# A change to a kernel

A Trainium2 kernel in raw Bass. Each change is traced through the code before it is run; then its result is given, and at the end why.

## The inputs

From the reference program:

~~~python
kernel_name = 'mk_prb_d2_jaxref_r4_60d1b3'
~~~

The reference program's inputs, by name, type and shape:

~~~text
L0_attn_x: float32 [2, 2048, 256]
L0_attn_W_z: float32 [256, 256]
L0_attn_W_params: float32 [96, 256]
L0_attn_conv_w: float32 [256, 1, 4]
L0_attn_W_dt: float32 [256, 64]
L0_attn_b_dt: float32 [256]
L0_attn_A_log: float32 [256, 16]
L0_attn_D: float32 [256]
L0_attn_W_out: float32 [256, 256]
L0_ffn_controller: float32 [256, 16, 4]
L0_ffn_f1: float32 [256, 16, 4, 64]
L0_ffn_f2: float32 [16, 4, 64, 256]
L0_ffn_bias: float32 [16, 4, 64]
L1_attn_fw_Win: float32 [256, 1024]
L1_attn_fw_convw: float32 [512, 4]
L1_attn_fw_convb: float32 [512]
L1_attn_fw_Wx: float32 [512, 48]
L1_attn_fw_Wdt: float32 [16, 512]
L1_attn_fw_bdt: float32 [512]
L1_attn_fw_Alog: float32 [512, 16]
L1_attn_fw_D: float32 [512]
L1_attn_fw_Wout: float32 [512, 256]
L1_attn_bw_Win: float32 [256, 1024]
L1_attn_bw_convw: float32 [512, 4]
L1_attn_bw_convb: float32 [512]
L1_attn_bw_Wx: float32 [512, 48]
L1_attn_bw_Wdt: float32 [16, 512]
L1_attn_bw_bdt: float32 [512]
L1_attn_bw_Alog: float32 [512, 16]
L1_attn_bw_D: float32 [512]
L1_attn_bw_Wout: float32 [512, 256]
L1_attn_fwn_w: float32 [256]
L1_attn_fwn_b: float32 [256]
L1_attn_fin_w: float32 [256]
L1_attn_fin_b: float32 [256]
L1_attn_ff_W1: float32 [256, 512]
L1_attn_ff_b1: float32 [512]
L1_attn_ff_W2: float32 [512, 256]
L1_attn_ff_b2: float32 [256]
L1_ffn_W_exp: float32 [256, 1024]
L1_ffn_b_exp: float32 [1024]
L1_ffn_up_weights: float32 [10, 512, 2, 2]
L1_ffn_up_bias: float32 [1024]
L1_ffn_down_weights: float32 [10, 512, 2, 2]
L1_ffn_W_con: float32 [1024, 256]
L1_ffn_b_con: float32 [256]
L1_ffn_down_bias: float32 [256]
~~~

## The kernel

This version passes the check below. Parts that the changes do not touch are left out, as marked.

~~~python
from contextlib import ExitStack
import concourse.bass as bass
from concourse import mybir
ALU = mybir.AluOpType
ACT = mybir.ActivationFunctionType
F32 = mybir.dt.float32
BF16 = mybir.dt.bfloat16
AX = mybir.AxisListType
P = 128
E = 256
C = E // P
B = 2
L = 2048
T = B * L
TT = 512
TC = 1024
NS = 16
KC = 4
PAD = KC - 1
# ... lines 20 to 23 left out
EPS = 1e-5
ds = bass.ds
class Mem:
    used = []
    def __init__(self, nc, ctx, tag):
        self.nc, self.ctx, self.tag = nc, ctx, tag
    def sb(self, name, shape, dt=F32):
        return self.ctx.enter_context(self.nc.sbuf_tensor(f"{self.tag}_{name}", shape, dt))
    def ps(self, name, shape, dt=F32):
        return self.ctx.enter_context(self.nc.psum_tensor(f"{self.tag}_{name}", shape, dt))
    def sem(self, name):
        Mem.used.append(self.nc.alloc_semaphore(name=f"{self.tag}_{name}"))
        return Mem.used[-1]
# ... lines 37 to 39 left out
    Mem.used = []
# ... lines 41 to 43 left out
        zeroed, step = m.sem("zeroed"), m.sem("step")
        block = ctx.enter_context(nc.Block())
        @block.vector
        def _(dve):
            dve.memset(k.mean[:], 1.0 / E)
            dve.memset(k.xn[:, :, :, 0:PAD], 0.0)
            dve.memset(k.xn[:, :, :, PAD + L:LP], 0.0).then_inc(zeroed, 1)
        @block.gpsimd
        def _(pool):
            pool.memset(k.ident[:], 0.0).then_inc(step, 1)
            pool.wait_ge(step, 1)
            pool.affine_select(out=k.ident[:], in_=k.ident[:], compare_op=ALU.not_equal, fill=1.0,
                               base=0, pattern=[[-1, P]], channel_multiplier=1).then_inc(step, 1)
# ... lines 57 to 62 left out
def layernorm(nc, k, src, load=None, save=None, before=None):
    with ExitStack() as ctx:
        m = Mem(nc, ctx, "ln" if load is not None else "ln1")
        stat, var = m.ps("mean", [P, 2, TT]), m.ps("var", [P, 2, TT])
        sq = m.sb("sq", [P, 2, C, TT])
        logv, r0, r2, ra, rstd = (m.sb(n, [P, 2, TT]) for n in ("logv", "r0", "r2", "ra", "rstd"))
        half_mean = m.sb("half_mean", [P, P])
        epst = m.sb("eps", [P, 1])
        PB = L // TT
        set_up, mean_ready, centred = m.sem("set_up"), m.sem("mean_ready"), m.sem("centred")
        squared, var_ready, root, root_ready = m.sem("squared"), m.sem("var_ready"), m.sem("root"), m.sem("root_ready")
        logged, newton, normed, saved = m.sem("logged"), m.sem("newton"), m.sem("normed"), m.sem("saved")
        loaded = [m.sem(f"loaded{q}") for q in range(PB)] if load is not None else None
        if before is not None:
            before.place(m)
        block = ctx.enter_context(nc.Block())
# ... lines 79 to 96 left out
        def _(sp):
            if load is not None:
                def body(b):
                    for q in range(PB):
                        sp.wait_ge(centred, b * (q + 2) + 1)
                        sp.dma_start(src[:, :, ds(b * L + q * TT, TT)],
                                     load.rearrange("(c p) t -> p c t", p=P)[:, :, ds(b * L + q * TT, TT)]
                                     ).then_inc(loaded[q], 16)
                over_batches(sp, body)
            if before is not None:
                def body(b):
                    for q in range(PB):
                        before.load(sp, b * PB + q, b * (PB // 2) + q // 2, q % 2)
                over_batches(sp, body)
        @block.gpsimd
        def _(pool):
            pool.sem_inc(normed, 2)
            def body(b):
                for q in range(PB):
                    i = b * PB + q
                    if save is not None:
                        pool.wait_ge(before.added, 2 + (i + 1))
                        pool.dma_start(save.rearrange("(c p) t -> p c t", p=P)[:, :, ds(b * L + q * TT, TT)],
                                       src[:, :, ds(b * L + q * TT, TT)]).then_inc(saved, 16)
                    pool.wait_ge(newton, 4 + 2 * i + 2)
                    for c in range(C):
                        xs = k.xn[:, c, b, ds(PAD + q * TT, TT)]
                        ins = pool.tensor_tensor(xs, xs, rstd[:, q % 2, :], ALU.mult)
                    ins.then_inc(normed, 1)
            over_batches(pool, body)
            if save is not None:
                pool.wait_ge(saved, 16 * B * PB)
# ... lines 129 to 189 left out
                def centre(q):
                    i = b * PB + q
                    dve.wait_ge(mean_ready, i + 1)
                    for c in range(C):
                        ins = dve.scalar_tensor_tensor(
                            out=k.xn[:, c, b, ds(PAD + q * TT, TT)], in0=src[:, c, ds(b * L + q * TT, TT)], scalar=-0.5,
                            in1=stat[:, q % 2, :], op0=ALU.mult, op1=ALU.add)
                    ins.then_inc(centred, 1)
# ... lines 198 to 213 left out
        banks = m.ps("banks", [P, 8, TT])
        self.banks = banks
# ... lines 216 to 263 left out
        ea, neg_a, mask, keep = (m.sb(n, [P, C * NS]) for n in ("ea", "neg_a", "mask", "keep"))
        den, rec, reff, rsum = (m.sb(n, [P, C * NS]) for n in ("den", "rec", "reff", "rsum"))
        rsum_t = m.sb("rsum_t", [NS, C, P])
        one = m.sb("one", [P, 1])
# ... lines 268 to 278 left out
        banks = r.banks
# ... lines 280 to 298 left out
        block = ctx.enter_context(nc.Block())
        def part(x, g, first=0):
# ... lines 301 to 645 left out
def experts0(nc, k, acc):
    GS, SL, F = 16, 64, 64
# ... lines 648 to 650 left out
    EG = 8
    NE = SL // EG
    KEPT = 4
# ... lines 654 to 656 left out
        perm_t = Mem(nc, keep, "exp").sb("perm_t", [P, T])
# ... lines 658 to 671 left out
            banks = m.ps("banks", [P, 8, TT])
# ... lines 673 to 681 left out
            def _(sp):
                ctl = a["controller"].rearrange("(c p) m -> p c m", p=P)
                for dst, src in ((ctrl[:, :, 0:SL], ctl), (ctrl[:, :, SL:P], ctl), (bias[:], a["bias"]),
                                 (tie[:], a["tie"])):
                    sp.dma_start(dst, src).then_inc(loaded, 16)
                first = a["f1"].rearrange("(c p) (e s) f -> p c e s f", p=P, s=EG)
                second = a["f2"].rearrange("(e q two) f d -> (two f) e q d", e=NE, two=2)
                for n in range(B * NE):
                    e, j = n % NE, n % 2
                    if n >= 2:
                        sp.wait_ge(in_ready, n - 1)
                    sp.dma_start(f1[:, j], first[:, :, e]).then_inc(f1_loaded[j], 16)
                    if n >= 2:
                        sp.wait_ge(fill_ready, 2 * (n - 1))
                    sp.dma_start(f2[:, j], second[:, e]).then_inc(f2_loaded[j], 16)
            @block.gpsimd
            def _(pool):
                for n in range(B * NE):
                    b, e = n // NE, n % NE
                    for h in range(2):
                        r = (2 * n + h) % KEPT
                        pool.wait_ge(act_kept, 2 * n + h + 1)
                        pool.wait_ge(dve_kept, 2 * n + h + 1)
                        pool.dma_start(z[b, :, e * EG + h * 4:e * EG + h * 4 + 4, :], inter[:, r]).then_inc(stored[r], 16)
                for r in range(KEPT):
                    pool.wait_ge(stored[r], 16 * (2 * B * NE // KEPT))
# ... lines 708 to 788 left out
                def relu(n):
                    j = n % 2
                    dve.wait_ge(in_ready, n + 1)
                    if n >= 2:
                        dve.wait_ge(fill_ready, 2 * (n - 1))
                    at = n % NE * (EG // 2)
                    dve.tensor_tensor(inner[:, j], hidden[j].rearrange("p (s g) -> p s g", g=P),
                                      bias[:, at:at + EG // 2].unsqueeze(2).broadcast_to([P, EG // 2, P]),
                                      ALU.add).then_inc(biased, 1)
                    dve.wait_ge(biased, n + 1)
                    dve.tensor_scalar(inner[:, j], inner[:, j], 0.0, None, ALU.max).then_inc(inner_ready, 1)
# ... lines 800 to 914 left out
        self.acc, self.perm_t, self.z, self.ident = acc, perm_t, z, ident
# ... lines 916 to 981 left out
def mixer1(nc, k):
# ... lines 983 to 987 left out
    SLOTS, HR = 4, 3
# ... lines 989 to 1014 left out
    with ExitStack() as ctx:
# ... lines 1016 to 1021 left out
        centre = m.sb("centre", [P, 2, P])
        wsum = m.sb("wsum", [P, MB])
        one, eps, zero = m.sb("one", [P, 1]), m.sb("eps", [P, 1]), m.sb("zero", [P, PAD])
# ... lines 1025 to 1036 left out
        res, sq = m.sb("res", [P, 2, C, TT]), m.sb("sq", [P, C, TT])
        yf = lin.rearrange("p (c t) -> p c t", c=C)
        logv, r0 = (m.sb(n, [P, TT]) for n in ("logv", "r0"))
        mid = sq[0:32, 0, :].bitcast(BF16)
        banks = m.ps("banks", [P, 8, TT])
# ... lines 1042 to 1055 left out
        stored, yf_loaded = [m.sem(f"stored{j}") for j in range(2)], m.sem("yf_loaded")
        LOADS = 19 * 16
        block = ctx.enter_context(nc.Block())
# ... lines 1059 to 1160 left out
        def _(pool):
            def times_u(p, g, hf):
                pool.wait_ge(soft_done, p * MB + g + 1)
                pool.wait_ge(u_ready, p * MB + g + 1)
                ins = pool.tensor_tensor(half(dtu[:, g, :], hf), half(dt[:, g, :], hf), half(u[:, p % 2, g, :], hf), ALU.mult)
# ... lines 1166 to 1175 left out
            def drives(un, hf):
# ... lines 1177 to 1182 left out
                ins = pool.tensor_tensor(half(side_in[:, 2, :], hf), half(spread[:, i % SLOTS, :], hf),
# ... lines 1184 to 1203 left out
        def _(act):
            def save_state(un):
# ... lines 1206 to 1209 left out
                last = h[:, un % HR, 0:1] if way(p) else h[:, un % HR, TC - 1:TC]
                act.activation(state[:, at:at + 1], last, ACT.Copy)
            def decays(un):
# ... lines 1213 to 1217 left out
                act.activation(drive[un % 2] if pooled(un) else side_in[:, un % 2, :], dt[:, at // NS, :], ACT.Exp,
                               scale=neg_a[:, way(p), at:at + 1]).then_inc(decay_ready, 1)
            def keep_xi(p, g, hf):
                base = 0 if way(p) else PAD
# ... lines 1222 to 1236 left out
            def first_tap(p, g):
                j, key = g % 2, ("xi", p, g, 1)
                act.wait_ge(free[steps.bank(*key)], steps.full(*key))
                if p >= 2:
                    last = ("out", p - 2, 1, 1)
                    act.wait_ge(full[steps.bank(*last)], steps.full(*last))
                x0 = PAD if way(p) else 0
                act.activation(u[:, p % 2, g, :], x[:, j, x0:x0 + TC], ACT.Identity, bias=small[:, way(p), 0, g:g + 1],
                               scale=taps[:, way(p), g, 0:1]).then_inc(tap0, 1)
# ... lines 1246 to 1281 left out
            def soft_in(p, g):
# ... lines 1283 to 1287 left out
                bias = small[:, way(p), 1, g:g + 1]
# ... lines 1289 to 1394 left out
        def _(dve):
            def centre_wout(count):
# ... lines 1397 to 1400 left out
                for g in range(MB):
                    ins = dve.tensor_scalar(wout[:, g, :], wout[:, g, :], wsum[:, g:g + 1], None, ALU.add)
# ... lines 1403 to 1412 left out
            def rest_of(p, hf):
# ... lines 1414 to 1417 left out
                dve.tensor_tensor(half(rest, hf), side_bank(*key)[0:32, :], half(parts[0:32, p % 2, :], hf),
                                  ALU.subtract).then_inc(free[steps.bank(*key)], 1)
            def less_mid(p):
                dve.wait_ge(mid_ready, p + 1)
                dve.tensor_tensor(rest, rest, mid, ALU.subtract).then_inc(rest_less, 1)
            def soft(p, g, part):
                i = p * MB + g
                if part == 0:
                    dve.wait_ge(one_more, i + 1)
                    dve.scalar_tensor_tensor(out=dt[:, g, :], in0=dt[:, g, :], scalar=-1.0, in1=ex, op0=ALU.add,
                                             op1=ALU.subtract).then_inc(soft_step, 1)
                if part == 1:
                    dve.wait_ge(log_done, i + 1)
                    dve.wait_ge(soft_step, 2 * i + 1)
                    dve.tensor_tensor(dtu[:, g, :], dtu[:, g, :], dt[:, g, :], ALU.subtract).then_inc(soft_step, 1)
# ... lines 1433 to 1442 left out
            def near_root(p, hf):
                i, key = 2 * p + hf, ("var", p, hf)
                dve.wait_ge(root_ready, i + 1)
                dve.scalar_tensor_tensor(out=logv[:], in0=side_bank(*key), scalar=EPS, in1=logv[:], op0=ALU.add,
                                         op1=ALU.mult).then_inc(free[steps.bank(*key)], 1)
            def root_of(p, hf):
                key = ("var", p, hf)
                dve.wait_ge(free[steps.bank(*key)], steps.full(*key))
                dve.scalar_tensor_tensor(out=logv[:], in0=logv[:], scalar=-3.0, in1=r0[:], op0=ALU.add,
                                         op1=ALU.mult).then_inc(newton, 1)
            def normed(p, hf, c):
                i = 2 * p + hf
                dve.wait_ge(newton, i + 1)
                dve.wait_ge(res_kept, 2 * i + c + 1)
                ins = dve.scalar_tensor_tensor(out=res[:, hf, c, :], in0=res[:, hf, c, :], scalar=norm_s[:, 0, c:c + 1],
                                               in1=logv[:], op0=ALU.mult, op1=ALU.mult)
                if way(p):
                    ins.then_inc(scaled, 1)
                elif c == C - 1:
                    ins.then_inc(y_out, 1)
            def joined(p, hf, c):
# ... lines 1464 to 1466 left out
                dve.wait_ge(scaled, 2 * i + c + 1)
                dve.wait_ge(yf_loaded, 16 * (i + 1))
                ins = dve.scalar_tensor_tensor(out=res[:, hf, c, :], in0=res[:, hf, c, :], scalar=norm_s[:, 1, c:c + 1],
                                               in1=yf[:, c, :], op0=ALU.add, op1=ALU.add)
                if c == C - 1:
                    ins.then_inc(y_out, 1)
# ... lines 1473 to 1513 left out
            dve.wait_ge(loaded, LOADS)
# ... lines 1515 to 1528 left out
            def scans(un):
# ... lines 1530 to 1539 left out
                step = slice(None, None, -1) if way(p) else slice(None)
# ... lines 1541 to 1550 left out
        def _(pe):
# ... lines 1552 to 1587 left out
            def project(p, c, hf, part):
                bank = into("out", p, c, hf) if part == 0 else side_bank("out", p, c, hf)
                if part == 0:
                    pe.wait_ge(gated, (p + 1) * MB)
                    pe.wait_ge(wout_ready, way(p) + 1)
# ... lines 1593 to 1650 left out
            pe.wait_ge(loaded, LOADS)
            pe.wait_ge(setup, 1)
            for hf in range(2):
                mm = pe.matmul(y_bank[:, hf, :], k.ident[:], win[:, 0, 0:TT], start=True, stop=True)
            mm.then_inc(y_opened, 1)
            for p in range(-1, NP + 1):
                for s in slots(p):
                    un = unit_no(p, 0, s)
                    if un == 0:
                        spread_b(0)
                    if 0 <= un and un + 1 < NU and not pooled(un + 1):
                        spread_b(un + 1)
                    late = un % NS == 2
                    if 2 <= un < NU + 2 and not late:
                        add(un - 2)
                    side(p, s)
                    if 2 <= un < NU + 2 and late:
                        add(un - 2)
H = 1024
# ... lines 1670 to 1722 stand in the diff
                    ins = dve.tensor_copy(swap[:, n, :].rearrange("p (a two s) -> p a two s", two=2, s=s)[:, :, side, :],
# ... lines 1724 to 1963 stand in the diff
    Mem.used = []
    with ExitStack() as ctx:
        m = Mem(nc, ctx, "kept")
        k = Kept()
        k.ident = m.sb("ident", [P, P])
        k.mean = m.sb("mean", [P, P])
        k.sel = m.sb("sel", [96, NS, P], BF16)
        k.xn = m.sb("xn", [P, C, B, LP])
        k.a = a
        k.x1 = nc.dram_tensor("x1_scratch", (E, T), F32, kind="Internal").ap()
        k.yf, k.y = (nc.dram_tensor(n, (E, L + T), F32, kind="Internal").ap() for n in ("fw_scratch", "both_scratch"))
        constants(nc, k)
        with ExitStack() as first:
            acc = Mem(nc, first, "first").sb("acc", [P, C, T])
# ... lines 1978 to 1982 left out
        last(nc, k, out)
def _factors(w, upward):
    import numpy as np
    i = np.arange(H)
    own, cross = [], []
    for stage in range(LANE + ACROSS):
# ... lines 1989 to 1993 left out
        cross.append(leaves if (stage < LANE) == upward else arrives)
    order = list(range(LANE + ACROSS)) if upward else list(range(LANE + ACROSS))[::-1]
    return [np.stack([v[n].reshape(HB, P).T for n in order], axis=1) for v in (own, cross)]
def _laid_out(i):
# ... lines 1998 to 2000 left out
    def cols(name):
        return arr(name).reshape(-1, P).T
    a = {"xT": arr("L0_attn_x").transpose(2, 0, 1).reshape(E, T),
# ... lines 2004 to 2009 left out
    for way in ("fw", "bw"):
# ... lines 2011 to 2036 left out
~~~

## The check

Each version is built for the chip and then run in the instruction-level simulator with its race detector on. The run must end, and the outputs must be finite and agree with the reference within bounds. A version can fail by a data race, a semaphore race, a deadlock, NaN or inf, wrong values, a read of memory that it has not written, or a refusal by the build. The simulator fills memory that was never written with NaN and refuses most reads of bytes that still belong to an earlier tile. The race detector takes semaphore waits and drains, with what follows from them, as order. Queue order serves between TensorE's matmuls and transposes, except in the row-tile case below; on another engine it does not order a compute instruction's write after an earlier compute instruction's read, whatever the distance. It also counts as data races, when nothing orders them, two engines on one PSUM bank and 32-partition quadrant, reads included; two matmuls from different row tiles of one tiling mode into one bank and quadrant; and two Pool instructions in which different Q7 cores both read or both write the same 16 partitions, the cores being counted from each operand's start partition. A wait on an engine's compute instruction covers its earlier compute instructions. Most reads of SBUF or PSUM bytes last written under another tensor's name are refused, padding included.

## Change 1, to the kernel above

~~~diff
--- before.py
+++ after.py
@@ -1670,53 +1670,200 @@
 HB = H // P
 LANE = 7
 ACROSS = 3
-def butterflies(nc, k, up, down, spare, fac, loads):
+def last(nc, k, out):
+    FF = 512
+    FB = FF // P
+    NT = T // TT
+    W = E + 1
+    SLOT_STEPS = (0, 12, 11, 11, 11, 11, 0, 0)
+    a = k.a
     with ExitStack() as ctx:
-        m = Mem(nc, ctx, "fly")
+        m = Mem(nc, ctx, "fin")
+        up, down, spare = (m.sb(n, [P, HB, W]) for n in ("up", "down", "spare"))
+        fac = m.sb("fac", [P, 4, LANE + ACROSS, HB])
         swap, mat = m.sb("swap", [P, LANE, P]), m.sb("mat", [P, 4, P])
-        banks = m.ps("banks", [P, 4, TT])
-        swapped, half, mat_ready = m.sem("swapped"), m.sem("half"), m.sem("mat_ready")
-        turned, kept = m.sem("turned"), m.sem("kept")
-        scaled, crossed, ready = ([m.sem(f"{n}{w}") for w in range(2)] for n in ("scaled", "crossed", "ready"))
-        width = up.shape[2]
-        filled = m.sem("filled")
-        loaded = [m.sem(f"loaded{n}") for n in range(3)]
+        up_b, w_up = m.sb("up_b", [P, HB]), m.sb("w_up", [P, C, H])
+        w1, w2, b1 = m.sb("w1", [P, C, FF]), m.sb("w2", [P, FB, E]), m.sb("b1", [P, FB])
+        vec, add_b = m.sb("vec", [P, 5, C]), m.sb("add_b", [P, C])
+        y, x1 = m.sb("y", [P, 2, C, TT]), m.sb("x1", [P, 2, C, TT])
+        f, g, sq = m.sb("f", [P, FB, TT]), m.sb("g", [P, HB, TT]), m.sb("sq", [P, C, TT])
+        base = m.sb("base", [P, NT, C, TT])
+        logv, r0, ra, rstd = (m.sb(n, [P, TT]) for n in ("logv", "r0", "ra", "rstd"))
+        eps = m.sb("eps", [P, 1])
+        banks = m.ps("banks", [P, 8, TT])
+        (fac_loaded, down_loaded, up_loaded, w1_loaded, w2_loaded, filled, swapped, half, mat_ready, turned, kept, w_turned,
+         w_ready, biased, f_ready, f_kept, ff_ready, summed, mean_ready, centred, squared, var_ready, logged, root_ready,
+         newton, finished, up_ready, g_ready, down_ready, o_ready) = (m.sem(n) for n in (
+             "fac_loaded down_loaded up_loaded w1_loaded w2_loaded filled swapped half mat_ready turned kept w_turned "
+             "w_ready biased f_ready f_kept ff_ready summed mean_ready centred squared var_ready logged root_ready "
+             "newton finished up_ready g_ready down_ready o_ready").split())
+        scaled, crossed = ([m.sem(f"{n}{w}") for w in range(2)] for n in ("scaled", "crossed"))
+        y_loaded, x1_loaded = ([m.sem(f"{n}{j}") for j in range(2)] for n in ("y_loaded", "x1_loaded"))
+        stored = m.sem("stored")
         block = ctx.enter_context(nc.Block())
         way = [(up, 0, LANE, 0), (down, ACROSS, 0, 2)]
+        lane_steps = [(n, j) for n in range(LANE) for j in range(HB)]
+        begun = [sum(SLOT_STEPS[:i]) for i in range(NT + 1)]
+        def marks(i):
+            return [begun[i] + SLOT_STEPS[i] * q // 8 for q in range(9)]
         def buffers(w, n):
             return (way[w][0], spare) if n % 2 == 0 else (spare, way[w][0])
-        def across_act(act, w):
-            for n in range(ACROSS):
-                a, b = buffers(w, n)
-                if n:
-                    act.wait_ge(crossed[w], n * HB)
-                for j in range(HB):
-                    act.activation(b[:, j, :], a[:, j, :], ACT.Copy,
-                                   scale=fac[:, way[w][3], way[w][2] + n, j:j + 1]).then_inc(scaled[w], 1)
-        def across_dve(dve, w):
-            for n in range(ACROSS):
-                a, b = buffers(w, n)
-                stride = 1 << (n if w == 0 else ACROSS - 1 - n)
-                if n:
-                    dve.wait_ge(crossed[w], n * HB)
-                for j in range(HB):
-                    dve.wait_ge(scaled[w], n * HB + j + 1)
-                    dve.scalar_tensor_tensor(out=b[:, j, :], in0=a[:, j ^ stride, :],
-                                             scalar=fac[:, way[w][3] + 1, way[w][2] + n, j:j + 1], in1=b[:, j, :],
-                                             op0=ALU.mult, op1=ALU.add).then_inc(crossed[w], 1)
-            dve.wait_ge(crossed[w], ACROSS * HB)
-            dve.tensor_copy(way[w][0][:], spare[:]).then_inc(ready[w], 1)
+        def token_tile(ap, i, shift):
+            return ap.rearrange("(c p) t -> p c t", p=P)[:, :, shift + i * TT:shift + (i + 1) * TT]
         @block.sync
         def _(sp):
+            def load_y(i):
+                if i >= 2:
+                    sp.wait_ge(summed, i - 1)
+                sp.dma_start(y[:, i % 2], token_tile(k.y, i, L)).then_inc(y_loaded[i % 2], 16)
+            def load_x1(i):
+                if i >= 2:
+                    sp.wait_ge(finished, i - 1)
+                sp.dma_start(x1[:, i % 2], token_tile(k.x1, i, 0)).then_inc(x1_loaded[i % 2], 16)
             sp.wait_ge(filled, 1)
-            for group, signal in zip(loads, loaded):
-                for dst, src in group:
-                    sp.dma_start(dst, src).then_inc(signal, 16)
-            for group, signal in zip(loads, loaded):
-                sp.wait_ge(signal, 16 * len(group))
+            sp.dma_start(w1[:], a["W1"].rearrange("(c p) m -> p c m", p=P)).then_inc(w1_loaded, 16)
+            load_y(0)
+            for dst, src in ((b1[:], a["b1"]), (vec[:], a["vec"]), (up_b[:], a["up_bias"])):
+                sp.dma_start(dst, src).then_inc(w1_loaded, 16)
+            sp.dma_start(fac[:], a["factors"]).then_inc(fac_loaded, 16)
+            sp.dma_start(down[:, :, 0:E], a["W_con"].rearrange("(j p) e -> p j e", p=P)).then_inc(down_loaded, 16)
+            sp.dma_start(w2[:], a["W2"].rearrange("(c p) m -> p c m", p=P)).then_inc(w2_loaded, 16)
+            load_y(1)
+            sp.dma_start(up[:], a["exp"].rearrange("(j p) e -> p j e", p=P)).then_inc(up_loaded, 16)
+            load_x1(0)
+            load_x1(1)
+            for i in range(2, NT):
+                load_y(i)
+                load_x1(i)
+            for i in range(NT):
+                sp.wait_ge(o_ready, i + 1)
+                sp.dma_start(token_tile(out, i, 0), base[:, i]).then_inc(stored, 16)
+            sp.wait_ge(stored, 16 * NT)
+        @block.scalar
+        def _(act):
+            def across(w):
+                for n in range(ACROSS):
+                    src, dst = buffers(w, n)
+                    if n:
+                        act.wait_ge(crossed[w], n * HB)
+                    for j in range(HB):
+                        act.activation(dst[:, j, :], src[:, j, :], ACT.Copy,
+                                       scale=fac[:, way[w][3], way[w][2] + n, j:j + 1]).then_inc(scaled[w], 1)
+            def lanes(first, end):
+                for s in range(first, end):
+                    j = lane_steps[s][1]
+                    for w in range(2):
+                        act.wait_ge(turned, 2 * s + w + 1)
+                        act.activation(way[w][0][:, j, :], banks[:, w, 0:W], ACT.Copy).then_inc(kept, 1)
+            def relu(i, h):
+                act.wait_ge(f_ready, FB * i + h + 1)
+                if i:
+                    act.wait_ge(ff_ready, i)
+                act.activation(f[:, h, :], banks[:, 2 + h % 2, :], ACT.Relu, bias=b1[:, h:h + 1]).then_inc(f_kept, 1)
+            def square(i):
+                act.wait_ge(centred, i + 1)
+                if i:
+                    act.wait_ge(var_ready, i)
+                act.activation(sq[:], base[:, i], ACT.Square).then_inc(squared, 1)
+            def root(i):
+                act.wait_ge(var_ready, i + 1)
+                if i:
+                    act.wait_ge(finished, i)
+                act.activation(logv[:], banks[:, 7, :], ACT.Ln, bias=eps[:, 0:1]).then_inc(logged, 1)
+                act.wait_ge(logged, i + 1)
+                act.activation(r0[:], logv[:], ACT.Exp, scale=-0.5).then_inc(root_ready, 1)
+            act.preload_act_table_set("natural_log_exp_and_others")
+            act.wait_ge(w1_loaded, 64)
+            act.wait_ge(filled, 1)
+            for i in range(NT):
+                if i == NT - 1:
+                    across(0)
+                at = marks(i)
+                for h in range(FB):
+                    relu(i, h)
+                    lanes(at[h], at[h + 1])
+                if i == 0:
+                    act.wait_ge(fac_loaded, 16)
+                    act.wait_ge(down_loaded, 16)
+                    across(1)
+                lanes(at[4], at[5])
+                if i:
+                    square(i - 1)
+                lanes(at[5], at[7])
+                if i:
+                    root(i - 1)
+                lanes(at[7], at[8])
+            square(NT - 1)
+            root(NT - 1)
+            for i in range(NT):
+                for h in range(HB):
+                    act.wait_ge(up_ready, i * HB + h + 1)
+                    if i == 0 and h == 0:
+                        act.wait_ge(biased, 2)
+                    act.activation(g[:, h, :], banks[:, h % 4, :], ACT.Gelu, bias=up_b[:, h:h + 1]).then_inc(g_ready, 1)
         @block.vector
         def _(dve):
-            dve.memset(down[:, :, E:width], 0.0).then_inc(filled, 1)
+            def across(w):
+                for n in range(ACROSS):
+                    src, dst = buffers(w, n)
+                    stride = 1 << (n if w == 0 else ACROSS - 1 - n)
+                    if n:
+                        dve.wait_ge(crossed[w], n * HB)
+                    for j in range(HB):
+                        dve.wait_ge(scaled[w], n * HB + j + 1)
+                        dve.scalar_tensor_tensor(out=dst[:, j, :], in0=src[:, j ^ stride, :],
+                                                 scalar=fac[:, way[w][3] + 1, way[w][2] + n, j:j + 1], in1=dst[:, j, :],
+                                                 op0=ALU.mult, op1=ALU.add).then_inc(crossed[w], 1)
+            def lanes(first, end):
+                for s in range(first, end):
+                    n, j = lane_steps[s]
+                    for w in range(2):
+                        if s >= 2:
+                            dve.wait_ge(turned, 2 * (s - 2) + w + 1)
+                        dve.tensor_scalar(mat[:, (2 * s + w) % 4, :], k.ident[:],
+                                          fac[:, way[w][3], n + way[w][1], j:j + 1], None, ALU.mult).then_inc(half, 1)
+                    for w in range(2):
+                        one = mat[:, (2 * s + w) % 4, :]
+                        dve.wait_ge(half, 2 * s + w + 1)
+                        dve.scalar_tensor_tensor(out=one, in0=swap[:, n if w == 0 else LANE - 1 - n, :],
+                                                 scalar=fac[:, way[w][3] + 1, n + way[w][1], j:j + 1], in1=one,
+                                                 op0=ALU.mult, op1=ALU.add).then_inc(mat_ready, 1)
+            def residual(i):
+                dve.wait_ge(ff_ready, i + 1)
+                dve.wait_ge(y_loaded[i % 2], 16 * (i // 2 + 1))
+                for c in range(C):
+                    ins = dve.scalar_tensor_tensor(out=base[:, i, c, :], in0=banks[:, 4 + c, :], scalar=vec[:, 0, c:c + 1],
+                                                   in1=y[:, i % 2, c, :], op0=ALU.add, op1=ALU.add)
+                ins.then_inc(summed, 1)
+            def centre(i):
+                dve.wait_ge(mean_ready, i + 1)
+                dve.wait_ge(summed, i + 1)
+                for c in range(C):
+                    ins = dve.tensor_tensor(base[:, i, c, :], base[:, i, c, :], banks[:, 6, :], ALU.subtract)
+                ins.then_inc(centred, 1)
+            def finish(i):
+                dve.wait_ge(root_ready, i + 1)
+                dve.scalar_tensor_tensor(out=ra[:], in0=banks[:, 7, :], scalar=EPS, in1=r0[:], op0=ALU.add,
+                                         op1=ALU.mult).then_inc(newton, 1)
+                dve.wait_ge(newton, 5 * i + 1)
+                dve.scalar_tensor_tensor(out=ra[:], in0=ra[:], scalar=-0.5, in1=r0[:], op0=ALU.mult,
+                                         op1=ALU.mult).then_inc(newton, 1)
+                dve.wait_ge(newton, 5 * i + 2)
+                dve.scalar_tensor_tensor(out=rstd[:], in0=ra[:], scalar=1.5, in1=r0[:], op0=ALU.add,
+                                         op1=ALU.mult).then_inc(newton, 1)
+                dve.wait_ge(newton, 5 * i + 3)
+                dve.wait_ge(squared, i + 1)
+                dve.wait_ge(x1_loaded[i % 2], 16 * (i // 2 + 1))
+                for c in range(C):
+                    dve.scalar_tensor_tensor(out=base[:, i, c, :], in0=base[:, i, c, :], scalar=vec[:, 1, c:c + 1],
+                                             in1=rstd[:], op0=ALU.mult, op1=ALU.mult).then_inc(newton, 1)
+                for c in range(C):
+                    dve.wait_ge(newton, 5 * i + 4 + c)
+                    ins = dve.scalar_tensor_tensor(out=base[:, i, c, :], in0=base[:, i, c, :], scalar=add_b[:, c:c + 1],
+                                                   in1=x1[:, i % 2, c, :], op0=ALU.add, op1=ALU.add)
+                ins.then_inc(finished, 1)
+            dve.memset(eps[:], EPS)
+            dve.memset(down[:, :, E:W], 0.0).then_inc(filled, 1)
             for n in range(LANE):
                 s = 1 << n
                 for side in range(2):
@@ -1724,240 +1871,146 @@
                                           k.ident[:].rearrange("p (a two s) -> p a two s", two=2, s=s)[:, :, 1 - side, :])
             ins.then_inc(swapped, 1)
             dve.wait_ge(filled, 1)
-            dve.wait_ge(loaded[0], 16 * len(loads[0]))
-            across_dve(dve, 1)
+            dve.wait_ge(w1_loaded, 64)
+            dve.tensor_tensor(add_b[:], vec[:, 2, :], vec[:, 3, :], ALU.add).then_inc(biased, 1)
+            dve.wait_ge(biased, 1)
+            dve.tensor_tensor(add_b[:], add_b[:], vec[:, 4, :], ALU.add)
+            dve.wait_ge(fac_loaded, 16)
+            dve.wait_ge(down_loaded, 16)
+            across(1)
             dve.wait_ge(swapped, 1)
-            with dve.Fori(0, LANE) as n:
-                for j in range(HB):
-                    i = n * (2 * HB) + 2 * j
-                    for w in range(2):
-                        dve.wait_ge(turned, i + w + 1)
-                        dve.tensor_scalar(mat[:, (2 * j + w) % 4, :], k.ident[:], fac[:, way[w][3], ds(n + way[w][1], 1), j],
-                                          None, ALU.mult).then_inc(half, 1)
-                    for w in range(2):
-                        one = mat[:, (2 * j + w) % 4, :]
-                        sw = n if w == 0 else n * -1 + (LANE - 1)
-                        dve.wait_ge(half, i + w + 1)
-                        dve.scalar_tensor_tensor(out=one, in0=swap[:, ds(sw, 1), :].rearrange("p n q -> p (n q)"),
-                                                 scalar=fac[:, way[w][3] + 1, ds(n + way[w][1], 1), j], in1=one,
-                                                 op0=ALU.mult, op1=ALU.add).then_inc(mat_ready, 1)
-            across_dve(dve, 0)
+            for i in range(NT):
+                at = marks(i)
+                lanes(at[0], at[1])
+                if i >= 2:
+                    finish(i - 2)
+                lanes(at[1], at[4])
+                if i:
+                    centre(i - 1)
+                lanes(at[4], at[7])
+                residual(i)
+                lanes(at[7], at[8])
+                if i == NT - 2:
+                    across(0)
+            dve.wait_ge(crossed[0], ACROSS * HB)
+            dve.tensor_tensor(up_b[:], up_b[:], spare[:, :, E:W].rearrange("p j o -> p (j o)"), ALU.add).then_inc(biased, 1)
+            for n in range(HB * C):
+                dve.wait_ge(w_turned, n + 1)
+                dve.tensor_copy(w_up[:, n % C, n // C * P:(n // C + 1) * P], banks[:, n % 2, 0:P]).then_inc(w_ready, 1)
+                if n == 3:
+                    finish(NT - 2)
+                if n == 7:
+                    centre(NT - 1)
+            finish(NT - 1)
+            for i in range(NT):
+                dve.wait_ge(down_ready, i + 1)
+                dve.wait_ge(finished, i + 1)
+                for c in range(C):
+                    ins = dve.tensor_tensor(base[:, i, c, :], banks[:, 4 + 2 * (i % 2) + c, :], base[:, i, c, :], ALU.add)
+                ins.then_inc(o_ready, 1)
         @block.tensor
         def _(pe):
-            pe.sem_inc(turned, 4)
-            pe.wait_ge(ready[1], 1)
-            pe.wait_ge(loaded[1], 16 * len(loads[1]))
-            with pe.Fori(0, LANE) as n:
-                for j in range(HB):
+            def hidden(i, h):
+                n = FB * i + h
+                if h == 0:
+                    pe.wait_ge(y_loaded[i % 2], 16 * (i // 2 + 1))
+                if n >= 2:
+                    pe.wait_ge(f_kept, n - 1)
+                for c in range(C):
+                    mm = pe.matmul(banks[:, 2 + h % 2, :], w1[:, c, h * P:(h + 1) * P], y[:, i % 2, c, :],
+                                   start=c == 0, stop=c == C - 1)
+                mm.then_inc(f_ready, 1)
+            def feed(i, c):
+                pe.wait_ge(f_kept, FB * (i + 1))
+                if i == 0:
+                    pe.wait_ge(w2_loaded, 16)
+                if i:
+                    pe.wait_ge(summed, i)
+                for h in range(FB):
+                    mm = pe.matmul(banks[:, 4 + c, :], w2[:, h, c * P:(c + 1) * P], f[:, h, :], start=h == 0, stop=h == FB - 1)
+                if c == C - 1:
+                    mm.then_inc(ff_ready, 1)
+            def mean(i):
+                pe.wait_ge(summed, i + 1)
+                if i:
+                    pe.wait_ge(centred, i)
+                for c in range(C):
+                    mm = pe.matmul(banks[:, 6, :], k.mean[:], base[:, i, c, :], start=c == 0, stop=c == C - 1)
+                mm.then_inc(mean_ready, 1)
+            def variance(i):
+                pe.wait_ge(squared, i + 1)
+                if i:
+                    pe.wait_ge(finished, i)
+                for c in range(C):
+                    mm = pe.matmul(banks[:, 7, :], k.mean[:], sq[:, c, :], start=c == 0, stop=c == C - 1)
+                mm.then_inc(var_ready, 1)
+            def lanes(first, end):
+                for s in range(first, end):
+                    n, j = lane_steps[s]
                     for w in range(2):
-                        i = n * (2 * HB) + (2 * j + w)
-                        slot = (2 * j + w) % 4
-                        pe.wait_ge(mat_ready, i + 1)
-                        pe.wait_ge(kept, i + 1)
-                        pe.matmul(banks[:, slot, 0:width], mat[:, slot, :], way[w][0][:, j, :], start=True,
+                        if s == 0:
+                            pe.wait_ge(up_loaded, 16)
+                            pe.wait_ge(crossed[1], ACROSS * HB)
+                        pe.wait_ge(mat_ready, 2 * s + w + 1)
+                        if s:
+                            pe.wait_ge(kept, 2 * (s - 1) + w + 1)
+                        src = spare if w and n == 0 else way[w][0]
+                        pe.matmul(banks[:, w, 0:W], mat[:, (2 * s + w) % 4, :], src[:, j, :], start=True,
                                   stop=True).then_inc(turned, 1)
-        @block.scalar
-        def _(act):
-            act.sem_inc(kept, 4)
-            act.wait_ge(filled, 1)
-            act.wait_ge(loaded[0], 16 * len(loads[0]))
-            across_act(act, 1)
-            with act.Fori(0, LANE) as n:
-                for j in range(HB):
-                    for w in range(2):
-                        i = n * (2 * HB) + (2 * j + w)
-                        act.wait_ge(turned, 4 + (i + 1))
-                        act.activation(way[w][0][:, j, :], banks[:, (2 * j + w) % 4, 0:width], ACT.Copy).then_inc(kept, 1)
-            act.wait_ge(kept, 4 + 2 * LANE * HB)
-            act.wait_ge(ready[1], 1)
-            across_act(act, 0)
-def last(nc, k, out):
-    FF = 512
-    FB = FF // P
-    a = k.a
-    W = E + 1
-    with ExitStack() as keep:
-        mk = Mem(nc, keep, "fin")
-        up, down = mk.sb("up", [P, HB, W]), mk.sb("down", [P, HB, W])
-        up_b, w_up = mk.sb("up_b", [P, HB]), mk.sb("w_up", [P, C, H])
-        w1, w2, b1 = mk.sb("w1", [P, C, FF]), mk.sb("w2", [P, FB, E]), mk.sb("b1", [P, FB])
-        vec = mk.sb("vec", [P, 5, C])
-        add_b = mk.sb("add_b", [P, C])
-        with ExitStack() as ctx:
-            m = Mem(nc, ctx, "fina")
-            spare = m.sb("spare", [P, HB, W])
-            fac = m.sb("fac", [P, 4, LANE + ACROSS, HB])
-            butterflies(nc, k, up, down, spare, fac, [
-                [(fac[:], a["factors"]), (down[:, :, 0:E], a["W_con"].rearrange("(j p) e -> p j e", p=P))],
-                [(up[:], a["exp"].rearrange("(j p) e -> p j e", p=P))],
-                [(up_b[:], a["up_bias"]), (w1[:], a["W1"].rearrange("(c p) m -> p c m", p=P)),
-                 (w2[:], a["W2"].rearrange("(c p) m -> p c m", p=P)), (b1[:], a["b1"]), (vec[:], a["vec"])]])
-        with ExitStack() as ctx:
-            m = Mem(nc, ctx, "finb")
-            y, x1 = m.sb("y", [P, 2, C, TT]), m.sb("x1", [P, 2, C, TT])
-            f, g = m.sb("f", [P, FB, TT]), m.sb("g", [P, HB, TT])
-            res, sq, o = m.sb("res", [P, C, TT]), m.sb("sq", [P, C, TT]), m.sb("o", [P, 2, C, TT])
-            logv, r0, ra, rb, rstd = (m.sb(n, [P, TT]) for n in ("logv", "r0", "ra", "rb", "rstd"))
-            eps = m.sb("eps", [P, 1])
-            banks = m.ps("banks", [P, 8, TT])
-            (turned, w_ready, f_ready, f_kept, ff_ready, summed, up_ready, g_ready, mean_ready, centred, squared, var_ready,
-             logged, root_ready, newton, step, down_ready, o_ready) = (m.sem(n) for n in (
-                 "turned w_ready f_ready f_kept ff_ready summed up_ready g_ready mean_ready centred squared var_ready "
-                 "logged root_ready newton step down_ready o_ready").split())
-            loaded = [m.sem(f"loaded{j}") for j in range(2)]
-            stored = [m.sem(f"stored{j}") for j in range(2)]
-            slot_free = m.sem("slot_free")
-            NT = T // TT
-            STEPS = 8
-            block = ctx.enter_context(nc.Block())
-            @block.sync
-            def _(sp):
-                yd, xd, od = (v.rearrange("(c p) t -> p c t", p=P) for v in (k.y, k.x1, out))
-                with sp.Fori(0, NT // 2) as i2:
-                    for j in range(2):
-                        i = i2 * 2 + j
-                        sp.wait_ge(o_ready, i + 1)
-                        sp.dma_start(y[:, j], yd[:, :, ds(i * TT + L, TT)]).then_inc(loaded[j], 16)
-                        sp.dma_start(x1[:, j], xd[:, :, ds(i * TT, TT)]).then_inc(loaded[j], 16)
-            @block.gpsimd
-            def _(pool):
-                od = out.rearrange("(c p) t -> p c t", p=P)
-                pool.sem_inc(slot_free, 1)
-                with pool.Fori(0, NT // 2) as i2:
-                    for j in range(2):
-                        i = i2 * 2 + j
-                        pool.wait_ge(o_ready, 2 + (i + 1))
-                        pool.dma_start(od[:, :, ds(i * TT, TT)], o[:, j]).then_inc(stored[j], 16)
-                        pool.wait_ge(stored[j], i2 * 16 + 16)
-                        pool.sem_inc(slot_free, 1)
-            @block.tensor
-            def _(pe):
-                for j in range(HB):
-                    for c in range(C):
-                        n = j * C + c
-                        if n >= 4:
-                            pe.wait_ge(w_ready, n - 3)
-                        pe.transpose(banks[:, n % 4, 0:P], up[:, j, c * P:(c + 1) * P], k.ident[:]).then_inc(turned, 1)
-                pe.wait_ge(w_ready, HB * C)
-                with pe.Fori(0, NT // 2) as i2:
-                    for j in range(2):
-                        i = i2 * 2 + j
-                        pe.wait_ge(loaded[j], i2 * 32 + 32)
-                        pe.wait_ge(o_ready, 2 + i)
-                        for h in range(FB):
-                            for c in range(C):
-                                mm = pe.matmul(banks[:, h, :], w1[:, c, h * P:(h + 1) * P], y[:, j, c, :],
-                                               start=c == 0, stop=c == C - 1)
-                            mm.then_inc(f_ready, 1)
-                        for h in range(FB):
-                            pe.wait_ge(f_kept, i * FB + (h + 1))
-                        for c in range(C):
-                            for h in range(FB):
-                                mm = pe.matmul(banks[:, 6 + c, :], w2[:, h, c * P:(c + 1) * P], f[:, h, :],
-                                               start=h == 0, stop=h == FB - 1)
-                        mm.then_inc(ff_ready, 1)
-                        def up_block(h):
-                            if h >= 4:
-                                pe.wait_ge(g_ready, i * HB + (h - 3))
-                            for c in range(C):
-                                mm = pe.matmul(banks[:, h % 4, :], w_up[:, c, h * P:(h + 1) * P],
-                                               xnow(c, i2, j), start=c == 0, stop=c == C - 1)
-                            mm.then_inc(up_ready, 1)
-                        def xnow(c, i2, j):
-                            return k.xn[:, c, :, :].rearrange("p b t -> p (b t)")[
-                                :, ds(i2 * (2 * TT) + (i2 // 2) * (2 * PAD) + (j * TT + PAD), TT)]
-                        for h in range(4):
-                            up_block(h)
-                        pe.wait_ge(summed, i + 1)
-                        for c in range(C):
-                            mm = pe.matmul(banks[:, 6, :], k.mean[:], res[:, c, :], start=c == 0, stop=c == C - 1)
-                        mm.then_inc(mean_ready, 1)
-                        for h in range(4, HB):
-                            up_block(h)
-                        pe.wait_ge(squared, i + 1)
-                        for c in range(C):
-                            mm = pe.matmul(banks[:, 7, :], k.mean[:], sq[:, c, :], start=c == 0, stop=c == C - 1)
-                        mm.then_inc(var_ready, 1)
-                        for h in range(HB):
-                            pe.wait_ge(g_ready, i * HB + (h + 1))
-                            for c in range(C):
-                                mm = pe.matmul(banks[:, 4 + c, :], down[:, h, c * P:(c + 1) * P], g[:, h, :],
-                                               start=h == 0, stop=h == HB - 1)
-                        mm.then_inc(down_ready, 1)
-            @block.scalar
-            def _(act):
-                act.wait_ge(w_ready, HB * C)
-                with act.Fori(0, NT) as i:
-                    for h in range(FB):
-                        act.wait_ge(f_ready, i * FB + (h + 1))
-                        act.activation(f[:, h, :], banks[:, h, :], ACT.Relu, bias=b1[:, h:h + 1]).then_inc(f_kept, 1)
-                    def gelu(h):
-                        act.wait_ge(up_ready, i * HB + (h + 1))
-                        act.activation(g[:, h, :], banks[:, h % 4, :], ACT.Gelu, bias=up_b[:, h:h + 1]).then_inc(g_ready, 1)
-                    for h in range(4):
-                        gelu(h)
-                    act.wait_ge(centred, i + 1)
-                    act.activation(sq[:], res[:], ACT.Square).then_inc(squared, 1)
-                    for h in range(4, HB):
-                        gelu(h)
-                    act.preload_act_table_set("natural_log_exp_and_others")
-                    act.wait_ge(var_ready, i + 1)
-                    act.activation(logv[:], banks[:, 7, :], ACT.Ln, bias=eps[:, 0:1]).then_inc(logged, 1)
-                    act.wait_ge(logged, i + 1)
-                    act.activation(r0[:], logv[:], ACT.Exp, scale=-0.5).then_inc(root_ready, 1)
-            @block.vector
-            def _(dve):
-                dve.memset(eps[:], EPS)
-                for j in range(HB):
-                    for c in range(C):
-                        n = j * C + c
-                        dve.wait_ge(turned, n + 1)
-                        dve.tensor_copy(w_up[:, c, j * P:(j + 1) * P], banks[:, n % 4, 0:P]).then_inc(w_ready, 1)
-                dve.tensor_tensor(up_b[:], up_b[:], up[:, :, E:W].rearrange("p j o -> p (j o)"), ALU.add)
-                dve.tensor_tensor(add_b[:], vec[:, 3, :], vec[:, 4, :], ALU.add).then_inc(o_ready, 2)
-                dve.wait_ge(o_ready, 2)
-                with dve.Fori(0, NT // 2) as i2:
-                    for j in range(2):
-                        i = i2 * 2 + j
-                        dve.wait_ge(ff_ready, i + 1)
-                        dve.wait_ge(loaded[j], i2 * 32 + 32)
-                        for c in range(C):
-                            ins = dve.scalar_tensor_tensor(out=res[:, c, :], in0=banks[:, 6 + c, :], scalar=vec[:, 0, c:c + 1],
-                                                           in1=y[:, j, c, :], op0=ALU.add, op1=ALU.add)
-                        ins.then_inc(summed, 1)
-                        dve.wait_ge(summed, i + 1)
-                        dve.wait_ge(mean_ready, i + 1)
-                        for c in range(C):
-                            ins = dve.tensor_tensor(res[:, c, :], res[:, c, :], banks[:, 6, :], ALU.subtract)
-                        ins.then_inc(centred, 1)
-                        dve.wait_ge(root_ready, i + 1)
-                        dve.scalar_tensor_tensor(out=ra[:], in0=banks[:, 7, :], scalar=EPS, in1=r0[:], op0=ALU.add,
-                                                 op1=ALU.mult).then_inc(newton, 1)
-                        dve.wait_ge(newton, i * 3 + 1)
-                        dve.scalar_tensor_tensor(out=rb[:], in0=ra[:], scalar=-0.5, in1=r0[:], op0=ALU.mult,
-                                                 op1=ALU.mult).then_inc(newton, 1)
-                        dve.wait_ge(newton, i * 3 + 2)
-                        dve.scalar_tensor_tensor(out=rstd[:], in0=rb[:], scalar=1.5, in1=r0[:], op0=ALU.add,
-                                                 op1=ALU.mult).then_inc(newton, 1)
-                        dve.wait_ge(newton, i * 3 + 3)
-                        for c in range(C):
-                            dve.tensor_tensor(res[:, c, :], res[:, c, :], rstd[:], ALU.mult).then_inc(step, 1)
-                        for c in range(C):
-                            dve.wait_ge(step, i * STEPS + (c + 1))
-                            dve.tensor_scalar(res[:, c, :], res[:, c, :], vec[:, 1, c:c + 1], vec[:, 2, c:c + 1],
-                                              ALU.mult, ALU.add).then_inc(step, 1)
-                        for c in range(C):
-                            dve.wait_ge(step, i * STEPS + (3 + c))
-                            dve.tensor_tensor(res[:, c, :], res[:, c, :], x1[:, j, c, :], ALU.add).then_inc(step, 1)
-                        dve.wait_ge(down_ready, i + 1)
-                        dve.wait_ge(slot_free, i + 1)
-                        for c in range(C):
-                            dve.wait_ge(step, i * STEPS + (5 + c))
-                            ins = dve.scalar_tensor_tensor(out=o[:, j, c, :], in0=banks[:, 4 + c, :], scalar=add_b[:, c:c + 1],
-                                                           in1=res[:, c, :], op0=ALU.add, op1=ALU.add)
-                            ins.then_inc(step, 1)
-                        dve.wait_ge(step, i * STEPS + 8)
-                        dve.memset(eps[:], EPS).then_inc(o_ready, 1)
+            def upward(i, h):
+                b, at = i * TT // L, PAD + i * TT % L
+                n = i * HB + h
+                if n >= 4:
+                    pe.wait_ge(g_ready, n - 3)
+                for c in range(C):
+                    mm = pe.matmul(banks[:, h % 4, :], w_up[:, c, h * P:(h + 1) * P], k.xn[:, c, b, at:at + TT],
+                                   start=c == 0, stop=c == C - 1)
+                mm.then_inc(up_ready, 1)
+            def downward(i, h):
+                pe.wait_ge(g_ready, i * HB + h + 1)
+                if i >= 2 and h == 0:
+                    pe.wait_ge(o_ready, i - 1)
+                for c in range(C):
+                    mm = pe.matmul(banks[:, 4 + 2 * (i % 2) + c, :], down[:, h, c * P:(c + 1) * P], g[:, h, :],
+                                   start=h == 0, stop=h == HB - 1)
+                return mm
+            pe.wait_ge(w1_loaded, 64)
+            for i in range(NT):
+                at = marks(i)
+                for h in range(FB):
+                    hidden(i, h)
+                    lanes(at[h], at[h + 1])
+                if i:
+                    mean(i - 1)
+                lanes(at[4], at[5])
+                for c in range(C):
+                    feed(i, c)
+                    lanes(at[5 + c], at[6 + c])
+                if i:
+                    variance(i - 1)
+                lanes(at[7], at[8])
+            pe.wait_ge(crossed[0], ACROSS * HB)
+            for n in range(HB * C):
+                if n >= 2:
+                    pe.wait_ge(w_ready, n - 1)
+                else:
+                    pe.wait_ge(kept, 2 * len(lane_steps))
+                pe.transpose(banks[:, n % 2, 0:P], spare[:, n // C, n % C * P:(n % C + 1) * P], k.ident[:]).then_inc(w_turned, 1)
+                if n == 6:
+                    mean(NT - 1)
+            variance(NT - 1)
+            pe.wait_ge(w_ready, HB * C)
+            for i in range(NT):
+                if i == 0:
+                    pe.wait_ge(f_kept, FB * NT)
+                    pe.wait_ge(summed, NT)
+                if i == 1:
+                    pe.wait_ge(finished, NT)
+                for h in range(HB):
+                    upward(i, h)
+                for h in range(HB):
+                    mm = downward(i, h)
+                mm.then_inc(down_ready, 1)
 class Kept:
     pass
 def program(nc, a, out):
~~~

### Trace

1. The hunks, in order.
 - Hunk 1 removes `butterflies` and opens one `last`. It allocates up, down, spare, fac, swap, mat, w_up, w1, w2, two-slot y and x1, f, g, sq, base (8 tiles), four [P, TT] vectors and 8 PSUM banks. About 39 semaphores replace about 38.
 - SP streams all inputs and stores `base[:, i]`. ACT and DVE gain interleaved programs, and the dynamic loops become Python loops.
 - Hunk 2 builds add_b from vec rows 2, 3 and 4 and runs `across(1)`. It mixes lane steps with residual, centre and finish, then does `across(0)`, the w_up copies and the final adds.
 - PE uses banks 0-1 for lanes and transposes, 2-3 hidden, 4-5 feed, 6 mean and 7 variance. Later 0-3 serve upward and 4-7 downward. The gpsimd block goes.

2. Space. up, down and spare take 3·8224 = 24672 B. fac, swap and mat take 6912. w_up, w1 and w2 take 16384, and the small ones about 100. y, x1, f and g take 40960, sq 4096, base 32768 and the vectors 8192, for about 134080. The kept tensors add about 38000, with LP near 2054. That is about 172 KB against roughly 208 KiB, so it fits. PSUM is exactly 8 banks.

3. Lane schedule. SLOT_STEPS sums to 12+4·11 = 56 = 7·8 steps. `begun` is 0,0,12,23,34,45,56,56,56, and the marks for i=1 are 0,1,3,4,6,7,9,10,12. PE covers at[0..4], [4,5], [5,6], [6,7] and [7,8]; ACT and DVE cover the same range. No step is lost or doubled.

4. Lane semaphores. At s=0 PE waits up_loaded 16, crossed[1] 24 and mat_ready 1 and 2. At s=20 it waits mat_ready 41/42 and kept 39/40, so banks 0 and 1 have been read. At s=55 the waits are mat_ready 111/112 and kept 109/110. DVE rewrites slot (2s+w)%4 after `turned, 2 * (s - 2) + w + 1`, which covers that slot's last reader. `half` orders the in-place second write. ACT writes column j only after its own matmul's `turned`. Column reuse 8 steps later lies below the kept bound.

5. Is `spare` right in both roles? across(1) goes down→spare→down→spare. PE takes `spare if w and n == 0`, and ACT then writes down. The down readers of stage n=2 ended before crossed[1]=24, which PE waited for. across(0) ends in spare too, and both the transposes and the up_b addition read spare there. The removed copy back is therefore accounted for.

6. Does ACT's `across(0)` read `up` too early? It has no wait at n=0, and kept 112 is not waited there. The last lanes end in i=5. In i=6, relu(6,1) comes after them on ACT. PE hidden(6,3) has n=27 and waits f_kept 26, mean(5) follows it, DVE centre(5) waits mean_ready 6, and ACT square(5) waits centred 6. That chain covers the lane writes before i=7. Old PE reads of spare (s<8) are covered by `turned`. DVE's reads of up follow `scaled[0]`, which covers earlier ACT work.

7. Inside across, stage n waits crossed n·8 on both engines. Rewriting the other buffer thus follows all its readers. DVE also waits scaled n·8+j+1 before its in-place add. The zero column E:W is covered by `filled`, and eps comes before it on the same engine.

8. Hidden and feed. hidden n waits f_kept n-1, so bank 2+h%2 is free: n=4 waits 3, n=31 waits 30. relu(i) waits ff_ready i before rewriting f. feed(i) waits f_kept 4(i+1) and summed i, which frees banks 4-5. w1_loaded counts w1, b1, vec and up_b, 64 in all, and only the total is waited.

9. DMA slots. load_y(i) waits summed i-1, that is residual(i-2), itself after ff_ready and so after PE's reads of y. load_x1(i) waits finished i-1. Could SP's order block? load_y(3) sits behind load_x1(2), which needs finish(0) in DVE's i=2. finish(0) needs root(0) from ACT's i=1 and x1(0), neither of which needs y(3). load_y(7) sits behind finished 5, which is finish(4) in DVE's i=6. Each slot has one DMA in flight on its semaphore.

10. Norm chain. In slot i, mean(i-1) waits summed i and centred i-1. centre(i-1) waits mean_ready i. square(i-1) waits centred i and var_ready i-1. variance(i-1) waits squared i and finished i-1, from finish(i-2) earlier in DVE's same slot. root(j) waits finished j before overwriting logv and r0. newton grows by 5 per tile: waits 5i+1, +2, +3, then +4 and +5 match the increments. ra and rstd are rewritten only after their readers have been waited. Bank 7 is read by DVE only after root_ready, so ACT's Ln has ended and the two engines do not meet there.

11. Deadlock at the tail? DVE enters across(0) after residual(6), while ACT still needs root(5). That needs variance(5), with squared 6 and finished 5, both reachable. ACT then runs across(0) and relu(7). DVE continues with finish(5), centre(6) and residual(7). The transposes wait crossed[0] 24 and kept 112. At n=3 DVE does finish(6), whose root_ready 7 comes from ACT's i=7. PE issues mean(7) after transpose 6, and transpose 7 lets DVE reach centre(7). square(7), variance(7) with finished 7, root(7) and finish(7) then follow without a cycle.

12. Bank handover. Transpose n≥2 waits w_ready n-1, so the copy of n-2 has ended. upward(0) starts after w_ready 16, f_kept 32 and summed 8, freeing banks 0-5. Tile 1 waits finished 8 before downward uses banks 6-7. Tile i≥2 waits o_ready i-1. Upward n waits g_ready n-3. Does tile i+1's gelu overwrite g while downward(i) reads it? It waits an up_ready from matmuls issued after downward(i). The Trainium skill's TensorE page says matmuls complete in program order, so those reads are over.

13. Values. add_b holds vec 2+3+4, the same sum as the old split, and vec 1 scales with rstd. xn indexing gives b = i·512//2048 and at = PAD + (i·512)%2048, matching the old expression. up_b gains its column before `biased` reaches 2, which ACT waits. Final adds read one PSUM input each, legal by the VectorE rule in the Trainium skill's PSUM page. Stores wait o_ready i+1 and end at stored 128. ACT's preload precedes the Ln/Exp uses, and Gelu comes only after the last root; how the builder places Gelu's load is not printed.

14. Weighing. No unordered pair, cycle or wrong operand was found. The riskiest new access is ACT's unguarded first read of `up` in across(0), closed by `act.wait_ge(centred, i + 1)` in square(5) through the chain of step 6. The unseen lines around semaphore reuse leave a small doubt. The forecast is a pass.

Verdict before the run: it passes the check (chance of passing: 87 in 100).

### Result

The version passed the check.

## Why change 1 passed

A near version deadlocked:

~~~text
DeadlockException: Deadlock detected!
simulate(): machine quiescent with 21 timeline(s) still parked — deadlock:
  core 0 I-20838: parked on SemWait { wait: SyncWait { sync_type: semaphore, id: 180, ant_name: Some("fin_finished"), wait_mode: sem_ge_imm, wait_value: Some(1), wait_reg: None }, receive_overhead_ns: 0 }
  core 0 I-20924: parked on SemWait { wait: SyncWait { sync_type: semaphore, id: 169, ant_name: Some("fin_f_ready"), wait_mode: sem_ge_imm, wait_value: Some(7), wait_reg: None }, receive_overhead_ns: 4 }
[cut]
~~~

From that version to this one (the hunks that bear on the fault; 2 others are left out):

~~~diff
--- before.py
+++ after.py
@@ -1705,4 +1705,6 @@
         lane_steps = [(n, j) for n in range(LANE) for j in range(HB)]
         begun = [sum(SLOT_STEPS[:i]) for i in range(NT + 1)]
+        def marks(i):
+            return [begun[i] + SLOT_STEPS[i] * q // 8 for q in range(9)]
         def buffers(w, n):
             return (way[w][0], spare) if n % 2 == 0 else (spare, way[w][0])
@@ -1748,6 +1750,6 @@
                         act.activation(dst[:, j, :], src[:, j, :], ACT.Copy,
                                        scale=fac[:, way[w][3], way[w][2] + n, j:j + 1]).then_inc(scaled[w], 1)
-            def lanes(i):
-                for s in range(begun[i], begun[i + 1]):
+            def lanes(first, end):
+                for s in range(first, end):
                     j = lane_steps[s][1]
                     for w in range(2):
@@ -1777,15 +1779,19 @@
                 if i == NT - 1:
                     across(0)
+                at = marks(i)
                 for h in range(FB):
                     relu(i, h)
+                    lanes(at[h], at[h + 1])
                 if i == 0:
                     act.wait_ge(fac_loaded, 16)
                     act.wait_ge(down_loaded, 16)
                     across(1)
+                lanes(at[4], at[5])
                 if i:
                     square(i - 1)
-                lanes(i)
+                lanes(at[5], at[7])
                 if i:
                     root(i - 1)
+                lanes(at[7], at[8])
             square(NT - 1)
             root(NT - 1)
~~~

The easiest break was the order of work inside one slot, shared by PE and ACT. After hidden(i, h), PE runs `lanes(at[h], at[h + 1])`, and every step past s = 0 waits `kept, 2 * (s - 1) + w + 1`. Only ACT's lane copies raise `kept`.

In the near version ACT ran all four relus of a slot before its single `lanes(i)`. Slot 1 has marks 0, 1, 3, 4, 6, and so on. PE did hidden(1,0), step 0, hidden(1,1), then stopped at step 1 on kept 1. ACT had passed relu(1,1) and waited for f_ready 4 + 2 + 1 = 7, which only hidden(1,2) raises, behind PE's blocked step. The message prints that `fin_f_ready` wait at 7. PE's own wait is not in the printed part, and neither is the near version's PE loop, so that half is inferred: ACT's wait at 7 puts PE between hidden(1,1) and hidden(1,2), which is where this version's PE loop has steps 1 and 2. The `fin_finished` wait at 1 matches SP's load_x1(2), a consequence.

Now ACT runs `lanes(at[h], at[h + 1])` after each relu, from the same `marks`. It copies step 0 before waiting for relu(1,1), so kept 1 arrives. Later, mean(0) follows PE's lanes to 6, centre(0) follows DVE's lanes to 6, and square(0) follows ACT's lanes to 7, without a cycle. The deciding rule is in the code: each queue waits in its written order. A chip run is not run.

The trace in hindsight. The forecast was right. The recounts agree with the code: 39 and 38 semaphores, the 56 steps, the slot 1 marks and the wait values. The weak place is coverage. Step 3 gives the marks and says "No step is lost or doubled", but equal ranges do not exclude a cycle. Where ACT's copies stand among its relus was never run through slot 1. Step 11 traces deadlock at the tail only, and step 9 SP's loads, while the near version stopped in slot 1. Step 14's riskiest access, ACT's read of `up`, is soundly closed by step 6. The pass settles in the simulator the doubt about unseen lines and semaphore reuse.

To carry over. When one stage is interleaved with another across several in-order engines, run the first slot with real handshakes on each queue and check that every engine places the steps compatibly; equal step totals do not exclude a cycle.
